# A change to a kernel

A Trainium2 kernel in raw Bass. Each change is traced through the code before it is run; then its result is given, and at the end why.

## The kernel

This version passes the check below. Parts that the changes do not touch are left out, as marked.

~~~python
import itertools
import numpy as np
from contextlib import ExitStack, contextmanager
import concourse.bass as bass
from concourse import mybir
F32 = mybir.dt.float32
I32 = mybir.dt.int32
BF16 = mybir.dt.bfloat16
ALU = mybir.AluOpType
ACT = mybir.ActivationFunctionType
AX = mybir.AxisListType.X
P = 128
# ... lines 13 to 15 left out
TILES = NB * S // P
# ... lines 17 to 30 left out
        self.ident, self.ones, self.upto, self.before, self.iota = c["ident"], c["ones"], c["upto"], c["before"], c["iota"]
# ... lines 32 to 1727 left out
                    v.wait_ge(ex_q_done, i + 1)
                    v.scalar_tensor_tensor(f.qt[:, i % 2, :], q_bank[:, :], 0.0, f.ex_q[:], ALU.max, ALU.add).then_inc(q_ready, 1)
                def finish_k(i, g):
                    v.wait_ge(ex_k_done, CG * i + g + 1)
                    v.wait_ge(va_moved, CG * i + g + 1)
                    v.scalar_tensor_tensor(f.k[:, i % 2, g * GT:(g + 1) * GT, :], key_part(g), 0.0, f.ex_k[:, g], ALU.max, ALU.add).then_inc(k_ready, 1)
                def masked(i, g):
                    n = CG * i + g
                    v.wait_ge(sum_done, n + 1)
                    if n >= CG:
                        v.wait_ge(out_done, n - CG + 1)
                    got = sum_bank[:, 0:GT * (D + 1)].rearrange("p (j c) -> p j c", c=D + 1)
                    v.tensor_tensor(f.r[:, g, :, 0:D], got[:, :, 0:D], mask, ALU.mult)
                    v.tensor_tensor(f.r[:, g, :, D:D + HEADS8], got[:, :, D:D + 1].broadcast_to([P, GT, HEADS8]), mask8, ALU.mult).then_inc(r_ready, 1)
                def divide(i, g):
                    v.wait_ge(out_done, CG * i + g + 1)
                    o = o_bank[g][:, 0:GT * (D + HEADS8)].rearrange("p (j c) -> p j c", c=D + HEADS8)
                    den = f.den[:, g]
                    c.link(v.tensor_scalar(den, o[:, :, D:D + HEADS8], 1e-6, None, ALU.add))
                    c.link(v.reciprocal(den, den))
                    dst = z[:, i % 2, g * GT:(g + 1) * GT, :].rearrange("p j (h e) -> p j h e", e=HEADS8)
                    v.tensor_tensor(dst, o[:, :, 0:D].rearrange("p j (h e) -> p j h e", e=HEADS8), den.unsqueeze(3).broadcast_to([P, GT, HEADS8, HEADS8]), ALU.mult).then_inc(o_used, 1)
                for s in range(-1, NC8 + 1):
                    a, d = s + 1, s - 1
                    lo, hi = (0 if has(a) else 1), (2 if has(d) else 1)
                    if has(s):
                        lows(s)
                    if has(a):
                        c.link(v.tensor_reduce(mean[:, 0], chunk_of(a), AX, ALU.add))
                        c.link(v.tensor_scalar(mean[:, 0], mean[:, 0], -1.0 / D, None, ALU.mult))
                        v.tensor_tensor(x[:, a % 3], chunk_of(a), bc(mean[:, 0], D), ALU.add).then_inc(centred, 1)
                    if has(d):
                        v.wait_ge(dense_done, d + 1)
                        v.tensor_tensor(z[:, d % 2], d_bank[:, :].rearrange("p (j d) -> p j d", d=D), x[:, d % 3], ALU.add).then_inc(d_used, 1)
                    if has(s):
                        finish_q(s)
                    if has(a):
                        v.wait_ge(squared, squares_by(s - 1) + 1)
                        last = v.tensor_reduce(var[:, 0], sq[:, 0], AX, ALU.add)
                    if has(d):
                        v.wait_ge(squared, squares_by(s))
                        last = v.tensor_reduce(var[:, 1], sq[:, 1], AX, ALU.add)
                    c.link(last)
                    if has(a):
                        c.link(v.tensor_scalar(ms, var[:, 0], 1.0 / D, None, ALU.mult))
                        last = v.tensor_scalar(var[:, 0], var[:, 0], 1.0 / D, 1e-5, ALU.mult, ALU.add)
                    if has(d):
                        last = v.tensor_scalar(var[:, 1], var[:, 1], 1.0 / D, 1e-6, ALU.mult, ALU.add)
                    last.then_inc(var_ready, 1)
                    if has(s):
                        for g in range(CG):
                            finish_k(s, g)
                    v.wait_ge(std_ready, s + 2)
                    c.link(v.reciprocal(mean[:, lo:hi, :], var[:, lo:hi, :]))
                    if has(a):
                        c.link(v.tensor_tensor(both, mean[:, 0], mean[:, 0], ALU.mult))
                        c.link(v.tensor_tensor(both, both, ms, ALU.mult))
                        v.tensor_scalar(both, both, 1e-6, None, ALU.add).then_inc(ms_ready, 1)
                        c.link(v.tensor_tensor(x[:, a % 3], x[:, a % 3], bc(mean[:, 0], D), ALU.mult))
                    if has(s):
                        masked(s, 0)
                    if has(a):
                        v.wait_ge(rms_ready, a + 1)
                        c.link(v.reciprocal(std, both))
                        if a >= 2:
                            v.wait_ge(turn_done, turns_of(a - 3))
                        c.link(v.tensor_tensor(y[:, a % 2], x[:, a % 3], bc(std, D), ALU.mult))
                        c.link(v.tensor_tensor(y[:, a % 2], y[:, a % 2], wide(n1), ALU.mult))
                        v.sem_inc(y_ready, 1)
                    if has(s):
                        masked(s, 1)
                        divide(s, 0)
                    if has(d):
                        c.link(v.tensor_tensor(c_[:], z[:, d % 2], bc(mean[:, 1], D), ALU.mult))
                        c.link(v.tensor_tensor(c_[:], c_[:], wide(n2), ALU.mult))
                        c.link(v.tensor_tensor(c_[:], c_[:], z[:, d % 2], ALU.add))
                        c.link(v.tensor_tensor(chunk_of(d), chunk_of(d), c_[:], ALU.add))
                    if has(s):
                        divide(s, 1)
TILE_SENDS = 18
# ... lines 1808 to 1814 stand in the diff
    V16 = I16 - ACT_SLOTS
    step_of = lambda n: n // V16 * I16 + n % V16
    GROUPS = TILES // GP
    SENDS = 8
    with ExitStack() as ctx:
        sb = lambda name, shape: t.sb("a1_" + name, shape, ctx=ctx)
        x = sb("x", [P, GP, 2, D])
        sq = sb("sq", [P, GP, D])
        mean = sb("mean", [P, GP])
        var = sb("var", [P, GP])
        xt = sb("xt", [D + 1, 2, GP, P])
        xq = sb("xq", [D + 1, 2, GP, P])
        xk = sb("xk", [P, 2, GP, S])
        wsum = sb("wsum", [D + 1, NH])
        ks = sb("k", [P, 2, NH, S])
        vf = sb("vf", [P, 2, NH, 2, D])
        vb = sb("vb", [P, 2, 2, 4, D])
        top = sb("top", [P, RD, Q4, NH * S])
        over = sb("over", [P, ACT_SLOTS, Q4, NH, S])
        qs = sb("qs", [P, 2, ACT_SLOTS, NH * Q4])
        ex = sb("ex", [P, 512])
        ln = sb("ln", [P, 512])
        a = sb("a", [P, 2, NH, S])
        at = sb("at", [P, 2, 4, P])
        ot = sb("ot", [P, 2, GP, S])
        sg = sb("sg", [P, GP, S])
        y = sb("y", [P, GP, S])
        sums, den_b, turn_b, q_b, any_b, out_b = t.bank[0:2], t.bank[2], t.bank[3], t.bank[4:6], t.bank[6], t.bank[7]
        own_xt = lambda k, m: xt[:, k // GP % 2, k % GP, m * S:(m + 1) * S]
        names = ["own", "centred", "squared", "var_ready", "std_ready", "x_ready", "xt_turned", "xt_moved",
                 "wsum_ready", "ks_done", "q_done", "top_done", "sum_done", "ex_done", "den_done", "ln_done", "add_done", "a_done",
                 "turn_done", "at_moved", "vf_done", "vf_moved", "vb_done", "vb_moved", "out_done", "o_moved", "sg_done", "y_ready", "fan_done", "h_added", "over_done", "qs_ready"]
        names += [f"pool_row{n}" for n in range(SENDS)]
        with t.stage("z") as (block, z):
            @block.vector
            def _(v):
                v.memset(xt[D:D + 1, :, :, :], 1.0)
                v.memset(xq[D:D + 1, :, :, :], 1.0)
        with t.stage(*names) as (block, own, centred, squared, var_ready, std_ready, x_ready, xt_turned, xt_moved,
                                 wsum_ready, ks_done, q_done, top_done, sum_done, ex_done, den_done, ln_done, add_done, a_done,
                                 turn_done, at_moved, vf_done, vf_moved, vb_done, vb_moved, out_done, o_moved, sg_done, y_ready, fan_done, h_added, over_done, qs_ready, *sent):
            @block.gpsimd
            def _(p):
                for k in range(TILES):
                    p.wait_ge(top_done, V16 * k + 1)
                    by_row.send_some(p, FIRST_SENDS + k * TILE_SENDS, TILE_SENDS, sent[k % SENDS])
                for one in sent:
                    p.wait_ge(one, 16 * TILE_SENDS * TILES // SENDS)
            @block.vector
            def _(v):
                c = Chain(v, own)
                def centre(g):
                    hg = t.h[:, g * GP:(g + 1) * GP, :]
                    c.link(v.tensor_reduce(mean[:], hg, AX, ALU.add))
                    c.link(v.tensor_scalar(mean[:], mean[:], -1.0 / D, None, ALU.mult))
                    if g >= 1:
                        v.wait_ge(xt_turned, 2 * g)
                    v.tensor_tensor(x[:, :, 0, :], hg, bc(mean[:], D), ALU.add).then_inc(centred, 1)
                def variance(g):
                    v.wait_ge(squared, g + 1)
                    c.link(v.tensor_reduce(var[:], sq[:], AX, ALU.add))
                    v.tensor_scalar(var[:], var[:], 1.0 / D, 1e-5, ALU.mult, ALU.add).then_inc(var_ready, 1)
                def scaled(g):
                    hg = t.h[:, g * GP:(g + 1) * GP, :]
                    v.wait_ge(std_ready, g + 1)
                    c.link(v.reciprocal(mean[:], var[:]))
                    v.tensor_tensor(x[:, :, 1, :], x[:, :, 0, :], bc(mean[:], D), ALU.mult)
                    v.tensor_tensor(x[:, :, 0, :], x[:, :, 0, :], bc(mean[:], D), ALU.mult).then_inc(x_ready, 1)
                    v.wait_ge(x_ready, g + 1)
                    c.link(v.tensor_tensor(hg, hg, x[:, :, 0, :], ALU.add))
                    c.link(v.tensor_tensor(hg, hg, fan_b.unsqueeze(1).broadcast_to([P, GP, D]), ALU.add))
                def gated(g):
                    v.wait_ge(sg_done, g + 1)
                    if g >= 1:
                        v.wait_ge(fan_done, g)
                    v.tensor_tensor(y[:], ot[:, g % 2], sg[:], ALU.mult).then_inc(y_ready, 1)
                def add(g):
                    v.wait_ge(fan_done, g + 1)
                    hg = t.h[:, g * GP:(g + 1) * GP, :]
                    v.tensor_tensor(hg, hg, any_b[:, :].rearrange("p (k d) -> p k d", d=D), ALU.add).then_inc(h_added, 1)
                c.link(v.tensor_reduce(wsum[:], wq.rearrange("p (h w) -> p h w", w=D), AX, ALU.add))
                v.tensor_scalar(wsum[:], wsum[:], -1.0, None, ALU.mult).then_inc(wsum_ready, 1)
                centre(0)
                variance(0)
                scaled(0)
                for k in range(TILES):
                    v.wait_ge(ks_done, k + 1)
                    v.wait_ge(qs_ready, k + 1)
                    for i in range(V16):
                        n = k * V16 + i
                        if n >= RD:
                            v.wait_ge(sum_done, step_of(n - RD) + 1)
                        q = q_b[k % 2][:, :].rearrange("p (h q i) -> p i q h", h=NH, q=Q4)[:, i].unsqueeze(3).broadcast_to([P, Q4, NH, S])
                        kk = ks[:, k % 2].unsqueeze(1).broadcast_to([P, Q4, NH, S])
                        v.tensor_tensor(top[:, n % RD].rearrange("p q (h s) -> p q h s", s=S), q, kk, ALU.max).then_inc(top_done, 1)
                        g, r = k // GP, k % GP
                        if g + 1 < GROUPS and r == 3 and i == 2:
                            centre(g + 1)
                        if g + 1 < GROUPS and r == 3 and i == 7:
                            variance(g + 1)
                        if g + 1 < GROUPS and r == 3 and i == 13:
                            scaled(g + 1)
                        if g >= 1 and r == 1 and i == 4:
                            gated(g - 1)
                        if g >= 1 and r == 1 and i == 13:
                            add(g - 1)
                gated(GROUPS - 1)
                add(GROUPS - 1)
            @block.scalar
            def _(act):
                def turned_in(g, j):
                    act.wait_ge(xt_turned, 2 * g + j + 1)
                    if g >= 2:
                        act.wait_ge(out_done, GP * (g - 1))
                    b = any_b[:, :].rearrange("p (k m q i) -> p k m q i", k=4, m=2, q=Q4)
                    now = slice(4 * j, 4 * j + 4)
                    act.activation(xt[0:D, g % 2, now, :], any_b[0:D, :].rearrange("p (k s) -> p k s", k=4), ACT.Copy)
                    for m in range(2):
                        act.activation(xq[0:D, g % 2, now].rearrange("p k (q m i) -> p m k q i", q=Q4, m=2)[:, m], b[0:D, :, m], ACT.Copy)
                    for m in range(2):
                        r = slice(m * D, (m + 1) * D)
                        last = act.activation(xk[r, g % 2, now, :], any_b[r, :].rearrange("p (k m s) -> p m k s", k=4, m=2)[:, m], ACT.Copy)
                    last.then_inc(xt_moved, 1)
                def keys(k):
                    act.wait_ge(xt_moved, k // 4 + 1)
                    if k >= 2:
                        act.wait_ge(sum_done, I16 * (k - 1))
                    for e in range(NH):
                        last = act.activation(ks[:, k % 2, e, :], xk[:, k // GP % 2, k % GP, :], ACT.Copy, scale=wk[:, e:e + 1])
                    last.then_inc(ks_done, 1)
                def over_keys(k, part):
                    slot, q = part // Q4, part % Q4
                    if part == 0:
                        act.wait_ge(qs_ready, k + 1)
                        act.wait_ge(ks_done, k + 1)
                    if q == 0 and k >= 1:
                        act.wait_ge(sum_done, I16 * (k - 1) + V16 + slot + 1)
                    for e in range(NH):
                        at_q = e * Q4 + q
                        last = act.activation(over[:, slot, q, e, :], ks[:, k % 2, e, :], ACT.Relu, scale=-1.0, bias=qs[:, k % 2, slot, at_q:at_q + 1])
                    if q == Q4 - 1:
                        last.then_inc(over_done, 1)
                def hold(k):
                    act.wait_ge(q_done, k + 1)
                    held = q_b[k % 2][:, :].rearrange("p (n i) -> p i n", i=I16)[:, V16:I16, :]
                    act.activation(qs[:, k % 2], held, ACT.Copy).then_inc(qs_ready, 1)
                def squares(g):
                    act.wait_ge(centred, g + 1)
                    act.activation(sq[:], x[:, :, 0, :], ACT.Square).then_inc(squared, 1)
# ... lines 1964 to 1969 stand in the diff
                def log(k):
                    act.wait_ge(den_done, k + 1)
                    act.activation(ln[:], den_b[:, :], ACT.Ln, bias=1.0).then_inc(ln_done, 1)
                def exp2(k):
                    act.wait_ge(add_done, k + 1)
                    if k >= 2:
                        act.wait_ge(out_done, k - 1)
                    act.activation(a[:, k % 2].rearrange("p h s -> p (h s)"), sums[k % 2][:, :], ACT.Exp, scale=-0.125).then_inc(a_done, 1)
                def values(k):
                    act.wait_ge(vf_done, k + 1)
                    if k >= 2:
                        act.wait_ge(out_done, k - 1)
                    for m in range(2):
                        last = act.activation(vf[:, k % 2, :, m, :], any_b[:, :].rearrange("p (h w) -> p h w", w=D), ACT.Copy, scale=t.of_image[:, m:m + 1])
                    last.then_inc(vf_moved, 1)
                def backs(k):
                    act.wait_ge(vb_done, k + 1)
                    act.activation(vb[:, k % 2].rearrange("p m c w -> p (m c w)"), any_b[:, :], ACT.Copy).then_inc(vb_moved, 1)
                def move(k):
                    act.wait_ge(turn_done, k + 1)
                    if k >= 2:
                        act.wait_ge(out_done, k - 1)
                    for m in range(2):
                        last = act.activation(at[:, k % 2, :, m * S:(m + 1) * S].rearrange("p c (q i) -> p c q i", q=Q4),
                                              turn_b[:, :].rearrange("p (c q m i) -> p m c q i", q=Q4, m=2, i=I16)[:, m], ACT.Copy)
                    last.then_inc(at_moved, 1)
                def outs(k):
                    act.wait_ge(out_done, k + 1)
                    if k >= 2 * GP and k % GP == 0:
                        act.wait_ge(y_ready, k // GP - 1)
                    act.activation(ot[:, k // GP % 2, k % GP, :], out_b[:, k % 2 * S:k % 2 * S + S], ACT.Copy).then_inc(o_moved, 1)
                def gate(g):
                    act.wait_ge(o_moved, GP * (g + 1))
# ... lines 2003 to 2008 stand in the diff
                keys(0)
                turned_in(0, 1)
                hold(0)
                def over_some(k, lo, hi):
                    if k < TILES:
                        for part in range(lo, hi):
                            over_keys(k, part)
                for k in range(TILES + 1):
# ... lines 2017 to 2051 stand in the diff
            @block.tensor
            def _(pe):
                free = [None]
                def take_any(then):
                    if free[0] is not None:
                        pe.wait_ge(*free[0])
                    free[0] = then
                def turn_in(g, j):
                    pe.wait_ge(x_ready, g + 1)
                    take_any((xt_moved, 2 * g + j + 1))
                    for n in range(4):
                        last = pe.transpose(any_b[:, n * P:(n + 1) * P], x[:, 4 * j + n].rearrange("p a d -> p (a d)"), t.ident[:, :])
                    last.then_inc(xt_turned, 1)
                def queries(k):
                    pe.wait_ge(xt_moved, k // 4 + 1)
                    if k >= 2:
                        pe.wait_ge(top_done, V16 * (k - 1))
                        pe.wait_ge(over_done, ACT_SLOTS * (k - 1))
                    for e in range(NH):
                        for m in range(2):
                            last = pe.matmul(q_b[k % 2][m * D:(m + 1) * D, e * S:(e + 1) * S], wq[:, e * D:(e + 1) * D], own_xt(k, m), start=True, stop=True)
                    last.then_inc(q_done, 1)
                def offsets(k):
                    pe.wait_ge(ks_done, k + 1)
                    if k >= 2:
                        pe.wait_ge(a_done, k - 1)
                    pe.matmul(sums[k % 2][:, :], t.minus_image[:, :], ks[:, k % 2].rearrange("p h s -> p (h s)"), start=True, stop=False, skip_group_check=True)
                    pe.matmul(sums[k % 2][:, :], xq[:, k // GP % 2, k % GP, :], wsum[:].unsqueeze(2).broadcast_to([D + 1, NH, S]), start=False, stop=False, skip_group_check=True)
                def step(k, i):
                    n = k * V16 + i
                    if i < V16:
                        pe.wait_ge(top_done, n + 1)
                    else:
                        pe.wait_ge(over_done, ACT_SLOTS * k + i - V16 + 1)
                    for q in range(Q4):
                        rhs = top[:, n % RD, q, :] if i < V16 else over[:, i - V16, q].rearrange("p h s -> p (h s)")
                        last = pe.matmul(sums[k % 2][32 * q:32 * q + 32, :], t.pick_row[:, i, :], rhs, start=False, stop=(i == I16 - 1), skip_group_check=True)
                    last.then_inc(sum_done, 1)
                def den(k):
                    pe.wait_ge(ex_done, k + 1)
                    if k >= 1:
                        pe.wait_ge(ln_done, k)
                    pe.matmul(den_b[:, :], t.same_image[:, :], ex[:], start=True, stop=True).then_inc(den_done, 1)
                def add_log(k):
                    pe.wait_ge(ln_done, k + 1)
                    pe.matmul(sums[k % 2][:, :], t.eight[:, :], ln[:], start=False, stop=True, skip_group_check=True).then_inc(add_done, 1)
                def values(k):
                    pe.wait_ge(xt_moved, k // 4 + 1)
                    take_any((vf_moved, k + 1))
                    pe.matmul(any_b[:, :], xq[:, k // GP % 2, k % GP, :], wvf, start=True, stop=True).then_inc(vf_done, 1)
                def backs(k):
                    take_any((vb_moved, k + 1))
                    for m in range(2):
                        for e in range(2):
                            last = pe.matmul(any_b[e * D:(e + 1) * D, m * 256:(m + 1) * 256], own_xt(k, m), wvb[:, e * 256:(e + 1) * 256], start=True, stop=True)
                    last.then_inc(vb_done, 1)
                def turn(k):
                    pe.wait_ge(a_done, k + 1)
                    if k >= 1:
                        pe.wait_ge(at_moved, k)
                    for n in range(4):
                        last = pe.transpose(turn_b[:, n * P:(n + 1) * P], a[:, k % 2, 2 * n:2 * n + 2, :].rearrange("p e s -> p (e s)"), t.ident[:, :])
                    last.then_inc(turn_done, 1)
                def out(k):
                    pe.wait_ge(at_moved, k + 1)
                    pe.wait_ge(vf_moved, k + 1)
                    pe.wait_ge(vb_moved, k + 1)
                    if k >= 2:
                        pe.wait_ge(o_moved, k - 1)
                    dst = out_b[:, k % 2 * S:k % 2 * S + S]
                    for e in range(NH):
                        pe.matmul(dst, vf[:, k % 2, e].rearrange("p m w -> p (m w)"), a[:, k % 2, e, :], start=(e == 0), stop=False, skip_group_check=True)
                    for n in range(4):
                        for m in range(2):
                            last = pe.matmul(dst[m * D:(m + 1) * D, :], vb[:, k % 2, m, n, :], at[:, k % 2, n, m * S:(m + 1) * S], start=False, stop=(n == 3), skip_group_check=True)
                    last.then_inc(out_done, 1)
                def fan_in(g):
                    pe.wait_ge(y_ready, g + 1)
                    take_any((h_added, g + 1))
                    for j in range(GP):
# ... lines 2132 to 2139 left out
                for k in range(TILES + 1):
                    g, r = k // GP, k % GP
                    for i in range(I16):
# ... lines 2143 to 2161 left out
                        if g + 1 < GROUPS and 5 <= r < 7 and i == 12:
                            turn_in(g + 1, r - 5)
                        if 1 <= g < GROUPS and r == 1 and i == 9:
                            fan_in(g - 1)
                fan_in(GROUPS - 1)
# ... lines 2167 to 2809 left out
def shape_constants():
# ... lines 2811 to 2829 left out
    c["minus_image"] = np.where(query < 16 - ACT_SLOTS, -1.0, 1.0)[None, :] * (from_image[:, None] == image[None, :])
# ... lines 2831 to 2982 left out
~~~

## The check

Each version is built for the chip and then run in the instruction-level simulator with its race detector on. The run must end, and the outputs must be finite and agree with the reference within bounds. A version can fail by a data race, a semaphore race, a deadlock, NaN or inf, wrong values, a read of memory that it has not written, or a refusal by the build. The simulator fills memory that was never written with NaN and refuses most reads of bytes that still belong to an earlier tile.

## Change 1, to the kernel above

~~~diff
--- before.py
+++ after.py
@@ -1808,7 +1808,7 @@
 FIRST_SENDS = 440
 SECOND_SENDS = 224
 THIRD_SENDS = 296
-ACT_SLOTS = 2
+ACT_SLOTS = 3
 STEP_SENDS = 4
 def l1_attention(t, wq, wk, wvf, wvb, fan, fan_b, by_row):
     nc, NH, Q4, I16, RD, GP = t.nc, 8, 4, 16, 3, 8
@@ -1964,6 +1964,7 @@
                 def root(g):
                     act.wait_ge(var_ready, g + 1)
                     act.activation(var[:], var[:], ACT.Sqrt).then_inc(std_ready, 1)
+                    act.preload_act_table_set("natural_log_exp_and_others")
                 def exp1(k):
                     act.wait_ge(sum_done, I16 * (k + 1))
                     act.activation(ex[:], sums[k % 2][:, :], ACT.Exp, scale=-0.125).then_inc(ex_done, 1)
@@ -2003,6 +2004,7 @@
                     if g >= 1:
                         act.wait_ge(y_ready, g)
                     act.activation(sg[:], ot[:, g % 2], ACT.Sigmoid, scale=1.702).then_inc(sg_done, 1)
+                    act.preload_act_table_set("natural_log_exp_and_others")
                 squares(0)
                 root(0)
                 turned_in(0, 0)
@@ -2017,35 +2019,35 @@
                     g, r = k // GP, k % GP
                     if k >= 1:
                         exp1(k - 1)
-                    over_some(k, 0, 1)
+                    over_some(k, 0, 2)
                     if k >= 1:
                         log(k - 1)
-                    over_some(k, 1, 2)
+                    over_some(k, 2, 4)
                     if g >= 1 and r == 1:
                         gate(g - 1)
                     if k >= 1:
                         exp2(k - 1)
                     if g + 1 < GROUPS and r == 3:
                         squares(g + 1)
-                    over_some(k, 2, 4)
+                    over_some(k, 4, 6)
                     if k < TILES:
                         values(k)
                     if g + 1 < GROUPS and r == 3:
                         root(g + 1)
                     if k >= 1:
                         move(k - 1)
-                    over_some(k, 4, 5)
+                    over_some(k, 6, 8)
                     if k < TILES:
                         backs(k)
                     if k + 1 < TILES:
                         keys(k + 1)
-                    over_some(k, 5, 6)
+                    over_some(k, 8, 9)
                     if k >= 1:
                         outs(k - 1)
-                    over_some(k, 6, 7)
+                    over_some(k, 9, 11)
                     if k + 1 < TILES:
                         hold(k + 1)
-                    over_some(k, 7, 8)
+                    over_some(k, 11, 12)
                     if g + 1 < GROUPS and 5 <= r < 7:
                         turned_in(g + 1, r - 5)
                 gate(GROUPS - 1)
~~~

### Trace

1. The diff, hunk by hunk.
 - Hunk 1: `ACT_SLOTS` goes from 2 to 3. This reaches `V16 = I16 - ACT_SLOTS`, `step_of`, the shapes of `over` and `qs`, the waits on `top_done`, `over_done` and `sum_done`, and the constant `minus_image`.
 - Hunk 2: `root` ends with `act.preload_act_table_set("natural_log_exp_and_others")`. It names no buffer and no semaphore.
 - Hunk 3: the same call ends `gate`.
 - Hunk 4: the `over_some` ranges become 0-2, 2-4, 4-6, 6-8, 8-9, 9-11, 11-12. They touch `over`, `ks`, `qs` and `over_done`.

2. Numbers. `I16` is 16, so `V16` falls from 14 to 13. `step_of(n) = n // 13 * 16 + n % 13`: n = 12 gives 12, n = 13 gives 16, n = 26 gives 32. On PE, `step(k, i)` takes `top` for i < 13 and `over[:, i - 13]` for i = 13, 14, 15, which are slots 0, 1, 2. The shape [P, 3, 4, 8, 64] matches.

3. Do the `over_some` ranges cover all parts? There are 3 * 4 = 12 parts. The seven ranges join with no gap from 0 to 12. `over_done` rises at parts 3, 7 and 11, three per tile. PE waits for `ACT_SLOTS * k + i - V16 + 1`: for k = 0 that is 1, 2, 3, and for k = 5 it is 16, 17, 18. The counts agree.

4. Reuse of `over` slots. For part 8 (slot 2) of tile k, ACT waits for `sum_done` at 16(k-1) + 13 + 2 + 1 = 16k. `exp1(k - 1)`, issued earlier on ACT, already waits for 16k, so no new cycle comes from this wait.

5. Are `qs` and `ks` safe with the later parts? `keys(k + 1)` and `hold(k + 1)` write the other parity, while parts 8 to 11 read parity k % 2. `hold(k + 1)` overwrites `qs` parity (k+1) % 2, last read by the over parts of tile k-1. Those parts raised `over_done`, and PE consumed them before `sum_done` reached 16k, for which `exp1(k - 1)` waited. That closes it.

6. `top` has `RD` = 3 slots. For n = 3, Vector waits for `sum_done` at `step_of(0) + 1` = 1. For n = 13 (k = 1, i = 0) it waits for `step_of(10) + 1` = 11, PE's step 10 of tile 0. For n = 16 it waits for `step_of(13) + 1` = 17, the first step of tile 1. Each is the previous user of its slot.

7. `hold` reads `q_b` viewed as [p, i, n] with i from 13 to 15: 3 by 32 elements, the shape of `qs[:, k % 2]`. `at_q = e * Q4 + q` stays under 32. `minus_image` follows `query < 16 - ACT_SLOTS`, that is 13. The relu identity max(q, k) = k + relu(q - k) changes sign at the same query, so the sign bookkeeping moves with the constant.

8. Space. `over` grows from 16384 to 24576 bytes per partition and `qs` from 512 to 768 if elements are four bytes. The printed stage buffers then come to about 111 KiB. `t.h` and the constants are in left-out lines, so the total cannot be formed.

9. The preload. The Trainium skill's page on ScalarE activation LUTs lists `natural_log_exp_and_others` as a set with both exp and ln. Whether the builder method behaves as named is not visible; nothing printed speaks against it. It follows a Sqrt or a Sigmoid in issue order and carries no semaphore.

10. Which other code depends on the value of `V16`? The Vector loop is `for i in range(V16)`, and it hosts side work at fixed indices:
 - `r == 3 and i == 2`: `centre(g + 1)`
 - `r == 3 and i == 7`: `variance(g + 1)`
 - `r == 3 and i == 13`: `scaled(g + 1)`
 - `r == 1 and i == 4`: `gated(g - 1)`
 - `r == 1 and i == 13`: `add(g - 1)`

 With `V16` = 14 the last i was 13, so all five ran. With `V16` = 13, i ends at 12. Does the diff move the two tests on 13? Its hunks are at 1808, 1964, 2003 and 2017; none reaches the Vector block. Both tests are therefore never true.

11. Consequence of the lost `scaled(g + 1)`. `x_ready` is incremented only in `scaled`. `scaled(0)` before the loop gives 1. At k = 3, `centre(1)` and `variance(1)` still run, ACT does `squares(1)` and `root(1)`, and `std_ready` reaches 2 with no reader. At k = 5, i = 12, PE calls `turn_in(1, 0)`, whose `pe.wait_ge(x_ready, g + 1)` needs 2. No later instruction raises it to 2, so PE stops there.

12. Spread of the stop. ACT reaches `turned_in(1, 0)` at k = 5 and waits for `xt_turned` at 3, which holds 2. Vector can write at most three `top` slots ahead and then waits for `sum_done`, which PE no longer raises. GpSimd waits for `top_done`. No engine can release another.

13. Does this need more than one group? `GROUPS = TILES // GP` and `TILES` is `NB * S // P`; the value of `NB` is left out. Code such as `if g >= 2`, `k >= 2 * GP` and `fan_in(g - 1)` inside the loop is written for several groups. With exactly one group neither lost call would matter. The structure points firmly at two or more.

14. The lost `add(g - 1)` is a second break. `h_added` would only rise from the final `add(GROUPS - 1)`, while PE's `fan_in(0)` at k = 9 leaves `free[0] = (h_added, 1)` and its next `take_any` waits for it. PE already stopped at k = 5.

15. Could something fail earlier, in tiles 0 to 4? Steps 3 to 7 find ordered reuse of `over`, `qs`, `ks` and `top`, and no unwritten slot is read. The hang on `x_ready` is certain on every schedule once there are two groups. The left-out PE lines 2143 to 2161 cannot call `scaled`, where the printed code raises `x_ready`, since `scaled` is local to the Vector block and printed in full. The forecast is a hang: PE waits in `turn_in(1, 0)` for `x_ready` at 2, because `i == 13` lies outside `range(13)`.

Verdict before the run: it deadlocks (chance of passing: 3 in 100).

### Result

The version deadlocked.

~~~text
DeadlockException: Deadlock detected!
simulate(): machine quiescent with 21 timeline(s) still parked — deadlock:
  core 0 I-47280: parked on SemWait { wait: SyncWait { sync_type: semaphore, id: 234, ant_name: Some("top_done"), wait_mode: sem_ge_imm, wait_value: Some(92), wait_reg: None }, receive_overhead_ns: 8 }
  core 0 I-50629: parked on SemWait { wait: SyncWait { sync_type: semaphore, id: 235, ant_name: Some("sum_done"), wait_mode: sem_ge_imm, wait_value: Some(97), wait_reg: None }, receive_overhead_ns: 7 }
  core 0 I-53134: parked on SemWait { wait: SyncWait { sync_type: semaphore, id: 229, ant_name: Some("xt_turned"), wait_mode: sem_ge_imm, wait_value: Some(3), wait_reg: None }, receive_overhead_ns: 8 }
[cut]
~~~

## Trying a fix

Steps 10 and 11 found this fault. `xt_turned` 3 is ACT in `turned_in(1, 0)`; `sum_done` 97 is Vector at n = 81; `top_done` 92 fits GpSimd at k = 7. PE's line is cut. Both tests on 13 must follow `V16`, the lost `add` of step 14 included.

~~~diff
--- before.py
+++ after.py
@@ -1913,9 +1913,9 @@
                         if g + 1 < GROUPS and r == 3 and i == 7:
                             variance(g + 1)
-                        if g + 1 < GROUPS and r == 3 and i == 13:
+                        if g + 1 < GROUPS and r == 3 and i == V16 - 1:
                             scaled(g + 1)
                         if g >= 1 and r == 1 and i == 4:
                             gated(g - 1)
-                        if g >= 1 and r == 1 and i == 13:
+                        if g >= 1 and r == 1 and i == V16 - 1:
                             add(g - 1)
                 gated(GROUPS - 1)
~~~

Both calls again run after the last `top` write of their tile, so `x_ready` and `h_added` rise once per group, and PE has every Vector step it needs while Vector waits. At i = 12 `add` needs only `fan_in`, issued at i = 9. The risk is a later fault in tiles the first run never reached, such as an order in the left-out PE lines that conflicts with the later over parts. A pass is likely. Chance of passing: 88 in 100.

The patched version passed the check.

The pass confirms that both calls run again and that the waits behind them are met, in the tiles after k = 5 as well; the patched version was not run on a chip. It cures the fault and adds no wait. `ACT_SLOTS = 3`, the new ranges and the preloads all stay. No run tested the two lines apart, so the need for the `add` line rests on step 14. The tests on 2, 4 and 7 stay in range.

## Why change 1 failed

A wait needs an increment that is actually issued. The rule comes from the code: `x_ready` is raised in `scaled` alone and `h_added` in `add` alone, so each call has to run once per group. Before the change `V16` was 14, and i = 13 was the last index of the Vector loop. A chip would likely hang too (not run): the Trainium skill's page on debugging hangs names unsatisfiable semaphore waits as a cause.

The trace in hindsight. Steps 10 and 11 decided it, and both hold. The message settles step 13, which leaned on the code's structure because `NB` is left out: a wait for `xt_turned` at 3 exists only with a second group. It also bears out step 12 for ACT, Vector and GpSimd. The second break, the lost `add(g - 1)` of step 14, was not reached in the first run; the patched version mends it along with the first. The open space total of step 8 and the preload of step 9 caused no refusal, since the program was built and simulated, and the patched version keeps both and passes.

To carry over. When a constant that sets a loop's trip count shrinks, check every fixed-index test inside that loop against the new last index, and for each call that drops out list the semaphores it alone raises.
